# A change to a kernel

A Trainium2 kernel in raw Bass. Each change is traced through the code before it is run; then its result is given, and at the end why.

## The inputs

From the reference program:

~~~python
kernel_name = 'mk_early_fusion_d2_tok_img1024_r4_3d11f0'
~~~

The reference program's inputs, by name, type and shape:

~~~text
x: float32 [16, 3, 128, 128]
txt: float32 [16, 77, 256]
L0_tok_Wp: float32 [256, 768]
L0_tok_b: float32 [256]
L0_attn_Wq: float32 [256, 512]
L0_attn_Wkv: float32 [256, 1024]
L0_attn_Wo: float32 [512, 256]
L0_ffn_w_gate: float32 [256, 8]
L0_ffn_w_gate_up: float32 [8, 256, 2048]
L0_ffn_w_down: float32 [8, 1024, 256]
L1_attn_wq: float32 [256, 256]
L1_attn_wk: float32 [256, 256]
L1_attn_wv: float32 [256, 256]
L1_attn_wo_w: float32 [256, 256]
L1_attn_wo_b: float32 [256]
L1_ffn_attn_mask: bool [1024, 1024]
L1_ffn_Wg: float32 [256, 16]
L1_ffn_Wq: float32 [16, 256, 64]
L1_ffn_bq: float32 [16, 64]
L1_ffn_Wkv: float32 [16, 256, 128]
L1_ffn_bkv: float32 [16, 128]
L1_ffn_Wo: float32 [16, 64, 256]
L1_ffn_bo: float32 [256]
L1_ffn_ln_g: float32 [256]
L1_ffn_ln_b: float32 [256]
~~~

## The kernel

This version passes the check below. Parts that the changes do not touch are left out, as marked.

~~~python
import concourse.bass as bass
from concourse import mybir
from contextlib import ExitStack
IMAGES = 16
PATCHES = 64
TEXT = 77
SEQ = PATCHES + TEXT
D = 256
P = 128
KC = D // P
TILES = -(-IMAGES * SEQ // P)
ROWS = TILES * P
REST = SEQ - P
# ... lines 14 to 16 left out
H1, DH1 = 16, 16
V1 = DH1 + 1
HG = P // DH1
RQ = HG * REST
CH0 = INNER // P
KR = 32
# ... lines 23 to 35 left out
GT = TILES // GROUPS
HT = GT // 2
EXPW = KC * 2 * F + FK * D
# ... lines 39 to 60 left out
def fusion_kernel(nc, patches, txt, pos_table, row_vectors, w_tok, w_qkv0, w_o0, w_gate, w_gu, w_down,
                  w_qkv1, w_o1, rope, w_router, w_qkvf, b_qkvf, w_of, constants, out):
# ... lines 63 to 65 left out
    with ctx:
# ... lines 67 to 71 left out
        def over(name, buffer, at, width):
            return nc.alloc_sbuf_tensor_at(name, [P, width], f32, offset=starts[buffer] + 4 * at)[:, :]
# ... lines 74 to 79 left out
        v1_d = dram("v1_scratch", [ROWS, H1 * V1])
# ... lines 81 to 84 left out
        psum = ctx.enter_context(nc.psum_tensor("psum", [P, 8, 512], f32))
        const = sb("const", [P, C_WIDTH])
        ident = const[:, C_IDENT:C_IDENT + P]
        tri = const[:, C_TRI:C_TRI + P]
        blockones = const[:, C_BLOCK:C_BLOCK + P]
        headmask = const[:, C_HEAD:C_HEAD + 8]
# ... lines 91 to 108 left out
        wexp = sb("wexp", [P, 2 * EXPW])
# ... lines 110 to 118 left out
        work = sb("work", [P, 10024])
# ... lines 120 to 122 left out
        def S(name):
            if name not in sems:
                sems[name] = ctx.enter_context(nc.semaphore(name))
            return sems[name]
        def view(base, at, *shape):
            n = 1
            for x in shape:
                n *= x
            v = base[:, at:at + n]
            if len(shape) == 1:
                return v
            names = "abcd"[:len(shape)]
            return v.rearrange(f"p ({' '.join(names)}) -> p {' '.join(names)}", **dict(zip(names, shape)))
# ... lines 136 to 146 left out
        w0high = view(over("w0_high", "wexp", 0, KC * 3 * INNER), 0, KC, 3 * INNER)
        w0low = view(over("w0_low", "wexp", KC * 3 * INNER, KC * 3 * INNER), 0, KC, 3 * INNER)
# ... lines 149 to 200 left out
        wraw0 = view(wexp, 0, EXPW)
        whigh = over("w_high", "wexp", 0, 2 * EXPW)
# ... lines 203 to 205 left out
        yst = view(work, 8704, 2, D)
        yg = view(big, 0, 2, TILES, D)
        h0_img = h0_d[0:IMAGES * SEQ, :].rearrange("(b n) d -> b n d", n=SEQ)
        qkT1 = view(big, 2 * TILES * D, 4, ROWS)
        vst1 = view(work, 0, 2, H1, V1)
        rp = view(work, 544, 2, 3, P)
# ... lines 212 to 218 stand in the diff
        wr = view(wexp, 6016, 2, SEQ)
        wrT = view(wexp, 6298, 2, 2, RQ)
        avr = view(wexp, 6714, 2, HG, DH1)
        mr = view(wexp, 6970, 2)
        rr = view(wexp, 6972, 2)
        a1r = view(wexp, 6974, 2, 2, DH1)
        wts = view(big, 0, 2, 2, HG * SEQ)
        UNIT = 4 * SEQ
        FIRST_AT, LAST_AT = (0, UNIT + 4 * REST), (4 * P, UNIT)
        wT = view(big, 4512, 2, H1, P)
# ... lines 229 to 234 stand in the diff
        a1T_in = view(wexp, 7200, TILES, D)
        x3 = view(big, TILES * D, TILES, D)
        stg = view(work, 0, GT, 6)
        mvg = view(work, 40, GT, 2)
        rg = view(work, 56, GT)
        lg3 = view(work, 512, TILES, HF)
# ... lines 241 to 249 left out
        wf = view(wexp, 0, 2, KC, 3, 2 * DHF)
        wof = view(wexp, 1536, 2, D)
        bf = view(wexp, 2048, PAIRS, 3)
        hgp = view(wexp, 2072, 2, KC, 2, SEQ)
        qf = view(wexp, 3200, SEQ)
        kf = view(wexp, 3341, SEQ)
        vf = view(wexp, 10500, 2, SEQ)
        ef = view(wexp, 3623, SEQ)
        af = view(wexp, 3764, 2, SEQ)
        mf = view(wexp, 4046, 2)
        rf = view(wexp, 4048, 2)
        aofm = view(wexp, 4052, 2, 2, D)
        aofr = view(wexp, 5076, 2, 2, D)
# ... lines 263 to 270 left out
        def image_columns(x, c, lo, hi, b):
            return x.rearrange("p c (n i) -> p c n i", i=IMAGES)[:, c, lo:hi, ds(b, 1)].rearrange("p n o -> p (n o)")
        def image_rows(rows_d, lo, hi, b):
            return rows_d.rearrange("(n i) c -> n i c", i=IMAGES)[lo:hi, ds(b, 1), :]
# ... lines 275 to 281 left out
        DID = {name: n + 1 for n, name in enumerate((
# ... lines 283 to 287 left out
            "v1_ones",
# ... lines 289 to 297 left out
        def _(sp):
# ... lines 299 to 313 left out
            sp.dma_start(wrout_sb[:, :, :], w_router).then_inc(S("weights_ld"), 16)
# ... lines 315 to 323 left out
            sp.dma_start(wqkv1_sb, w_qkv1).then_inc(S("weights_ld"), 16)
            sp.dma_start(wo1_sb, w_o1).then_inc(S("weights_ld"), 16)
            sp.wait_ge(S("qkT_ready"), 2 * TILES + 2)
            for b in range(IMAGES):
# ... lines 328 to 331 left out
                sp.dma_start(vrest[:, s, :], v0_d[b * SEQ + P:b * SEQ + P + KR, :].unsqueeze(0).to_broadcast([CH0, KR, INNER])).then_inc(S(f"v0_ld{s}"), 16)
            sp.wait_ge(S("dve_did"), DID["tables_ready"])
# ... lines 334 to 339 left out
            for j in range(SLOT_TILES):
# ... lines 341 to 344 left out
                if j == 4:
                    sp.wait_ge(S("dve_did"), DID["moe_tok_ready"])
                    sp.dma_start(tok_d.rearrange("(t p) c -> p t c", p=P), tok[:, :, :]).then_inc(S("h2_st"), 16)
                if 4 <= j < 4 + GROUPS:
                    rows = slice((j - 4) * GT, (j - 3) * GT)
# ... lines 350 to 356 left out
            with sp.Fori(0, TILES // 2) as i:
                for s in range(2):
                    t = 2 * i + s
                    sp.wait_ge(S("qkr_ready"), t + 1)
                    sp.dma_start(rp[:, s, :, :], rope[:, ds(t, 1), :, :].rearrange("p o k n -> p (o k) n")).then_inc(S(f"rp_ld{s}"), 16)
# ... lines 362 to 364 left out
            with sp.Fori(0, IMAGES // 2) as i:
                for s in range(2):
                    b = 2 * i + s
                    sp.wait_ge(S("pv1_ps"), b + 1)
                    sp.dma_start(v1m[:, s, :, :], image_rows(v1_d, 0, P, b).rearrange("n o (h v) -> n (o h) v", h=H1)).then_inc(S(f"v1_ld{s}"), 16)
                    sp.dma_start(vraw[0:RQ, s, :], image_rows(v1_d, P, SEQ, b).rearrange("n o c -> o n c").to_broadcast([HG, REST, H1 * V1])).then_inc(S(f"v1_ld{s}"), 16)
# ... lines 371 to 374 left out
            for n, (lo, hi) in enumerate(A1_CHUNKS):
                sp.dma_start(a1T_in[:, lo:hi, :], ao1_d[lo * P:hi * P, :].rearrange("(t p) d -> p t d", p=P)).then_inc(S(f"aT_ld{n}"), 16)
# ... lines 377 to 407 left out
        def _(pool):
# ... lines 409 to 416 left out
            for n, (at, w_) in enumerate(((0, w_gu[0, :, 0:2048]), (2048, w_gu[0, :, 2048:4096]), (4096, w_down[0, :, :]))):
                pool.wait_ge(S("v0_ps"), 2 * n + 1)
                nc.gpsimd.dma_start(wraw0[:, at:at + 2048], w_).then_inc(S("wexp_ld"), 16)
# ... lines 420 to 426 left out
            pool.wait_ge(S("dve_did"), DID["tables_ready"])
            for e in range(1, EXPERTS):
                at = ((e + 1) % 2) * EXPW
# ... lines 430 to 434 left out
                nc.gpsimd.tensor_copy(f32r(whigh[:, at:at + EXPW]), wraw).then_inc(S("split"), 1)
                pool.wait_ge(S("split"), e + 3)
                nc.gpsimd.tensor_tensor(f32r(wlow[:, at:at + EXPW]), wraw, whigh[:, at:at + EXPW], ALU.subtract).then_inc(S("wexp_ready"), 1)
# ... lines 438 to 440 left out
            pool.wait_ge(S("h2_ld"), 32 * TILES)
            for s in range(2):
                pool.wait_ge(S(f"ys_st{s}"), 16 * ((SLOT_TILES + 1 - s) // 2 + 1))
            for t in range(TILES):
                if t >= RING:
# ... lines 446 to 451 stand in the diff
                for s in range(2):
                    b = 2 * i + s
# ... lines 454 to 465 stand in the diff
                    nc.gpsimd.tensor_tensor(vdiag[:, s, :, :, :], vraw[:, s, :].rearrange("p (g h v) -> p g h v", g=2, h=HG),
                                            restmask.unsqueeze(1).unsqueeze(3).to_broadcast([P, 2, HG, V1]), ALU.mult).then_inc(S("vdiag_ready"), 1)
            pool.wait_ge(S("xn1_ready"), TILES)
            nc.gpsimd.tensor_tensor(h[:, :, :], h[:, :, :], rowv[:, 1, :].unsqueeze(1).to_broadcast([P, TILES, D]), ALU.add).then_inc(S("pool_did"), 1)
            for g in range(GROUPS):
                pool.wait_ge(S("x3_ready"), (g + 1) * GT)
                nc.gpsimd.tensor_tensor(h[:, g * GT:(g + 1) * GT, :], h[:, g * GT:(g + 1) * GT, :], rowv[:, 4, :].unsqueeze(1).to_broadcast([P, GT, D]), ALU.add).then_inc(S("h3_ready"), 1)
# ... lines 473 to 483 left out
        def _(act):
# ... lines 485 to 505 left out
            nc.scalar.activation(f32r(w0high), wqkv_sb, ACT.Copy).then_inc(S("act_did"), 1)
# ... lines 507 to 510 left out
            def keep_qkT(t):
                for a in range(2):
                    act.wait_ge(S("qkT_ps"), 2 * t + a + 5)
                    nc.scalar.activation(qkT[:, 4 * a:4 * a + 4, ds(t * P, P)],
                                         psum[:, 6 + a, :].rearrange("p (k n) -> p k n", k=4), ACT.Copy).then_inc(S("qkT_ready"), 1)
            def keep_xT(t, s):
                act.wait_ge(S("xT_ps"), t + 1)
                nc.scalar.activation(f32r(xTh[:, s, :, :]), psum[:, 5, 0:D].rearrange("p (k n) -> p k n", k=KC), ACT.Copy).then_inc(S("xT_ready"), 1)
            def qkv_step(t, s, i, first=False, last=False):
# ... lines 520 to 523 left out
                nc.scalar.activation(vst[:, s, :], psum[:, 4, :], ACT.Copy).then_inc(S("v0_ready"), 1)
                if not first:
                    act.wait_ge(S("ssum_ready"), t)
                nc.scalar.activation(sq.rearrange("p (a n) -> p a n", a=2), psum[:, 2 * s:2 * s + 2, :], ACT.Square).then_inc(S("sq_ready"), 1)
                if not first:
# ... lines 529 to 532 left out
            qkv_step(0, 0, 0, first=True)
# ... lines 534 to 555 left out
            def keep_vs0(b):
# ... lines 557 to 559 left out
                nc.scalar.activation(vs[:, b % 2, :, :, :].rearrange("p c x n -> p c (x n)"), psum[:, 4:8, 0:2 * SEQ], ACT.Copy).then_inc(S("vs0_kept"), 1)
# ... lines 561 to 571 left out
            def keep_x2T(t, bank):
# ... lines 573 to 575 left out
                nc.scalar.activation(xT[:, :, :, :], psum[:, bank, :].rearrange("p (t k n) -> p t k n", t=2, k=KC), ACT.Copy).then_inc(S("rowsT_ready"), 2)
            def split_first(n):
                act.wait_ge(S("wexp_ld"), 16 * 3)
                w = slice(2048 * n, 2048 * n + 2048)
                nc.scalar.activation(f32r(whigh[:, EXPW:][:, w]), wraw0[:, w], ACT.Copy).then_inc(S("split"), 1)
# ... lines 581 to 598 left out
            act.wait_ge(S("dve_did"), DID["gmix_ready"])
# ... lines 600 to 606 left out
            def keep_xsT(j, s):
                act.wait_ge(S("xsT_ps"), j + 3)
                nc.scalar.activation(f32r(xTh[:, s, :, :]), psum[:, 6, 0:D].rearrange("p (k n) -> p k n", k=KC), ACT.Copy).then_inc(S("xsT_ready"), 1)
# ... lines 610 to 613 left out
            def keep_y(j, s, i):
                act.wait_ge(S("dn_ps"), 2 * j + 4)
                act.wait_ge(S(f"ys_st{s}"), 16 * (i + 1))
                nc.scalar.activation(yst[:, s, :], psum[:, 7, 0:D], ACT.Copy).then_inc(S("y_ready"), 1)
# ... lines 618 to 643 left out
            def keep_qkT1(t):
                act.wait_ge(S("qkT1_ps"), t + 3)
                nc.scalar.activation(qkT1[:, :, ds(t * P, P)], psum[:, 6, :].rearrange("p (k n) -> p k n", k=4), ACT.Copy).then_inc(S("qkT1_ready"), 1)
            def keep_x1T(t, s):
                act.wait_ge(S("rowsT_ps"), ROWS_X1 + t + 3)
                nc.scalar.activation(xT[:, s, :, :], psum[:, 5, 0:D].rearrange("p (k n) -> p k n", k=KC), ACT.Copy).then_inc(S("rowsT_ready"), 1)
            def qkv1_step(t):
# ... lines 651 to 655 left out
                act.wait_ge(S("dve_did"), DID["v1_ones"])
                nc.scalar.activation(vst1[:, s, :, 0:DH1], psum[:, 2 * s + 1, 0:D].rearrange("p (h v) -> p h v", h=H1), ACT.Copy).then_inc(S("v1_ready"), 1)
# ... lines 658 to 673 left out
            for s in range(2):
                act.sem_inc(S(f"a1_st{s}"), 16)
                act.sem_inc(S(f"a1r_st{s}"), 32)
            act.sem_inc(S("wT_ready"), 2)
            act.dma_start(ao1_d[IMAGES * SEQ:ROWS, :], zeros[0:ROWS - IMAGES * SEQ, :]).then_inc(S("zero_st"), 16)
            def exp1(b, s, u):
                act.wait_ge(S("s1_read"), 4 * b + u + 3)
# ... lines 681 to 692 stand in the diff
                    m = nc.scalar.activation(wr[0:RQ, g, :], psum[0:RQ, 7, g * SEQ:(g + 1) * SEQ], ACT.Exp, bias=mr[0:RQ, g:g + 1],
                                             scale=DH1 ** -0.5, accum_out=rr[0:RQ, g:g + 1])
                m.then_inc(S("wr_ready"), 1)
            def keep_wrT(b):
                act.wait_ge(S("wrT_ps"), b + 1)
                for n, rows in enumerate((P, REST)):
                    m = nc.scalar.activation(wrT[0:rows, n, :, :], psum[0:rows, 7, n * 2 * RQ:(n + 1) * 2 * RQ].rearrange("p (g i) -> p g i", g=2), ACT.Copy)
                m.then_inc(S("wrT_ready"), 1)
            def store_main(b, s):
                act.wait_ge(S("a1_ready"), b + 1)
                act.dma_start(image_rows(ao1_d, 0, P, b).rearrange("n o d -> n (o d)"), a1m[:, s, :, :].rearrange("p h v -> p (h v)")).then_inc(S(f"a1_st{s}"), 16)
            def store_rest(b, s):
                act.wait_ge(S("a1r_ready"), b + 2)
                for g in range(2):
                    act.dma_start(image_rows(ao1_d, P, SEQ, b)[:, :, g * P:(g + 1) * P].rearrange("q o (h d) -> (o h) q d", h=HG), a1r[0:RQ, s, g, :]).then_inc(S(f"a1r_st{s}"), 16)
            def image1_act(b, s, first=False, last=False):
                exp1(b, s, 1)
                keep_wT(b, s, 0)
# ... lines 711 to 721 stand in the diff
                keep_wrT(b)
                keep_wT(b, s, 3)
                keep_wT(b, s, 4)
            exp1(0, 0, 0)
            image1_act(0, 0, first=True)
            with act.Fori(0, IMAGES // 2 - 1) as i:
# ... lines 728 to 733 stand in the diff
                s = t % 2
                act.wait_ge(S("rowsT_ps"), ROWS_A1 + t + 3)
                if t >= 2:
                    act.wait_ge(S("product_ps"), PRODUCT_O1 + t + 1)
                nc.scalar.activation(xT[:, s, :, :], psum[:, s, 0:D].rearrange("p (k n) -> p k n", k=KC), ACT.Copy).then_inc(S("rowsT_ready"), 1)
            def root4(p_):
# ... lines 740 to 744 left out
            def keep_x3T(t):
# ... lines 746 to 749 left out
                nc.scalar.activation(x3T[:, s, :, :], psum[:, 5 + s, 0:D].rearrange("p (k n) -> p k n", k=KC), ACT.Copy).then_inc(S("xT_ready"), 1)
# ... lines 751 to 760 left out
            act.wait_ge(S("dve_did"), DID["lg3_ready"])
            nc.scalar.activation(lg3, lg3, ACT.Exp).then_inc(S("act_did"), 1)
            act.sem_inc(S("hgT_ready"), 4)
            with act.Fori(0, TILES // 2) as i:
                for s in range(2):
                    t = 2 * i + s
                    act.wait_ge(S("hg_ps"), t + 5)
                    for k in range(KC):
                        nc.scalar.activation(hgT[:, k, :, ds(t * GB, GB)].rearrange("p h b -> p b h"),
                                             psum[:, s, k * P:(k + 1) * P].rearrange("p (b h) -> p b h", b=GB), ACT.Copy).then_inc(S("hgT_ready"), 1)
# ... lines 771 to 773 left out
            def store_pair(p_):
# ... lines 775 to 777 left out
                act.dma_start(aof_bh[P:SEQ, 2 * p_:2 * p_ + 2, :], aofr[0:REST, s, :, :]).then_inc(S(f"aof_st{s}"), 16)
# ... lines 779 to 786 left out
            def root5(p_):
                act.wait_ge(S("ln_stats"), ROOT_5 + p_ + 1)
                at = 2 * p_ % GT
                nc.scalar.activation(rg[:, at:at + 2], mvg[:, at:at + 2, 1], ACT.Sqrt, bias=eps[:, :]).then_inc(S("ln_root"), 1)
# ... lines 791 to 802 left out
        def _(dve):
            c = Count()
            def step(ins):
                ins.then_inc(S("dve_step"), 1)
                dve.wait_ge(S("dve_step"), c.next())
            def root_tiles(lo, hi, n):
                for t in range(lo, hi):
                    m = nc.vector.bn_aggr(mv[:, t, :], st6[:, t, :])
                step(m)
                step(nc.vector.tensor_scalar(mv[:, lo:hi, 1], mv[:, lo:hi, 1], 1e-5, None, ALU.add))
                dve.sem_inc(S("ln_stats"), 1)
                dve.wait_ge(S("ln_root"), n)
                step(nc.vector.reciprocal(rstd[:, lo:hi], rstd[:, lo:hi]))
# ... lines 816 to 830 left out
            dve.sem_inc(S("dve_did"), 1)
# ... lines 832 to 846 left out
            def qk_step(t, s, ahead=2):
# ... lines 848 to 858 left out
                nc.vector.tensor_tensor(qkn[:, s, :].rearrange("p (g d) -> p g d", d=DH0),
                                        psum[:, 2 * s:2 * s + 2, :].rearrange("p a (g d) -> p (a g) d", d=DH0),
                                        snorm[:, s, :].unsqueeze(2).to_broadcast([P, 16, DH0]), ALU.mult).then_inc(S("qkn_ready"), 1)
# ... lines 862 to 993 left out
            step(nc.vector.tensor_tensor(cmp, total.unsqueeze(2).to_broadcast([P, EXPERTS, TILES]),
                                         q128.unsqueeze(1).to_broadcast([P, EXPERTS, TILES]), ALU.is_gt))
# ... lines 996 to 998 left out
            step(nc.vector.tensor_tensor(sum8, up_to, nt.unsqueeze(1).to_broadcast([P, EXPERTS, EXPERTS]), ALU.mult))
# ... lines 1000 to 1003 left out
            over_j = jm.unsqueeze(2).to_broadcast([P, SLOT_TILES, EXPERTS])
            step(nc.vector.tensor_tensor(cmpj, over_j, endf.unsqueeze(1).to_broadcast([P, SLOT_TILES, EXPERTS]), ALU.is_ge))
            step(nc.vector.tensor_reduce(ej, cmpj, X, ALU.add))
            step(nc.vector.tensor_scalar(moe_tab[:, 0, :], ej[0:1, :], 1.0, None, ALU.add))
            step(nc.vector.tensor_tensor(atj, cmpj, nt.unsqueeze(1).to_broadcast([P, SLOT_TILES, EXPERTS]), ALU.mult))
# ... lines 1009 to 1019 left out
            dve.sem_inc(S("dve_did"), 1)
            step(nc.vector.tensor_tensor(gmix, top2[:, :, 1], top2[:, :, 0], ALU.subtract))
            dve.sem_inc(S("dve_did"), 1)
            step(nc.vector.scalar_tensor_tensor(out=shiftf, in0=startf, scalar=float(P), in1=region, op0=ALU.mult, op1=ALU.subtract))
            step(nc.vector.tensor_tensor(to_ys, oh, shiftf.unsqueeze(1).unsqueeze(2).to_broadcast([P, TILES, 2, EXPERTS]), ALU.mult))
# ... lines 1025 to 1027 left out
            dve.sem_inc(S("dve_did"), 1)
# ... lines 1029 to 1032 left out
            dve.sem_inc(S("dve_did"), 1)
            dve.wait_ge(S("s0_ps"), 2 * IMAGES)
            for n in range(3):
                dve.wait_ge(S("split"), n + 1)
                w = slice(2048 * n, 2048 * n + 2048)
# ... lines 1038 to 1083 left out
            def scale1(p_):
                rows = slice(2 * p_, 2 * p_ + 2)
                dve.wait_ge(S("ln_root"), ROOT_3 + p_ + 1)
                step(nc.vector.reciprocal(rstd[:, rows], rstd[:, rows]))
                nc.vector.scalar_tensor_tensor(out=mv[:, rows, 0], in0=mv[:, rows, 0], scalar=-1.0, in1=rstd[:, rows],
                                               op0=ALU.mult, op1=ALU.mult).then_inc(S("scale_ready"), 1)
            dve.wait_ge(S("h2_ld"), 32 * TILES)
            combine_tile(0)
# ... lines 1092 to 1097 stand in the diff
            stats1(0)
            combine_tile(2)
            scale1(0)
            combine_tile(3)
            stats1(1)
            def rope_step(t):
# ... lines 1104 to 1108 left out
                nc.vector.tensor_tensor(ra, qk, rp[:, s, 0:2, :].unsqueeze(1).to_broadcast([P, 2, 2, P]), ALU.mult)
                step(nc.vector.tensor_tensor(rb, qk, rp[:, s, 1:3, :].unsqueeze(1).to_broadcast([P, 2, 2, P]), ALU.mult))
# ... lines 1111 to 1124 left out
            def less_max(b, s, u):
                base = 2 * (u % 2)
                dve.wait_ge(S("s1_ps"), 4 * b + u + 1)
                sc = psum[:, base:base + 2, 0:2 * SEQ].rearrange("p a (h j) -> p a h j", j=SEQ)
                best = max1[:, u % 2, :]
                step(nc.vector.tensor_reduce(best.rearrange("p (a h) -> p a h", a=2), sc, X, ALU.max))
                for at, lo, n in ((FIRST_AT[u % 2], 0, P), (LAST_AT[u % 2], P, REST)):
                    m = nc.vector.tensor_tensor(wts[:, s, u // 2, at:at + 4 * n].rearrange("p (a h j) -> p a h j", a=2, h=2), sc[:, :, :, lo:lo + n],
                                                best.rearrange("p (a h) -> p a h", a=2).unsqueeze(3).to_broadcast([P, 2, 2, n]), ALU.subtract)
                m.then_inc(S("s1_read"), 1)
            def max_rest(b):
                dve.wait_ge(S("sr_ps"), b + 3)
                step(nc.vector.tensor_reduce(mr[0:RQ, :], psum[0:RQ, 7, 0:2 * SEQ].rearrange("p (g j) -> p g j", g=2), X, ALU.max))
                nc.vector.tensor_scalar(mr[0:RQ, :], mr[0:RQ, :], -(DH1 ** -0.5), None, ALU.mult).then_inc(S("mr_ready"), 1)
            def divide_main(b, s, turn):
                dve.wait_ge(S("pv1_ps"), b + 3)
                dve.wait_ge(S(f"a1_st{s}"), 16 * (turn + 1))
                pv = psum[:, 6, 0:H1 * V1].rearrange("p (h v) -> p h v", v=V1)
                step(nc.vector.reciprocal(rs1, pv[:, :, DH1]))
                nc.vector.tensor_tensor(a1m[:, s, :, :], pv[:, :, 0:DH1], rs1.unsqueeze(2).to_broadcast([P, H1, DH1]), ALU.mult).then_inc(S("a1_ready"), 1)
            def divide_rest(b, s, turn):
                dve.wait_ge(S("avr_ps"), b + 1)
                dve.wait_ge(S(f"a1r_st{s}"), 32 * (turn + 1))
                step(nc.vector.reciprocal(rr[0:RQ, :], rr[0:RQ, :]))
                step(nc.vector.tensor_tensor(avr[0:RQ, :, :, :], psum[0:RQ, 7, 0:2 * P].rearrange("p (g h v) -> p g h v", g=2, h=HG),
                                             restmask[0:RQ, :].unsqueeze(1).unsqueeze(3).to_broadcast([RQ, 2, HG, DH1]), ALU.mult))
                step(nc.vector.tensor_reduce(a1r[0:RQ, s, :, :], avr[0:RQ, :, :, :].rearrange("p g h v -> p g v h"), X, ALU.add))
# ... lines 1152 to 1161 stand in the diff
                divide_rest(b, s, turn)
            less_max(0, 0, 0)
            less_max(0, 0, 1)
            image1_dve(0, 0, 0, first=True)
            with dve.Fori(0, IMAGES // 2 - 1) as i:
                c.enter(i, 18)
# ... lines 1168 to 1183 left out
            def scale3(p_):
                rows = slice(2 * p_, 2 * p_ + 2)
# ... lines 1186 to 1197 left out
            def over16(x):
                return x.unsqueeze(2).to_broadcast([P, TILES, HF])
# ... lines 1200 to 1202 left out
            dve.sem_inc(S("dve_did"), 1)
# ... lines 1204 to 1207 left out
            dve.sem_inc(S("dve_did"), 1)
            dve.wait_ge(S("pe_did"), PROBS_T)
            for rows, lo, n in ((P, 0, 2), (32, 2, 1)):
                def part(x):
                    return x[0:rows, lo * P:(lo + n) * P].rearrange("p (b s) -> p b s", s=IMAGES)
                nb = n * GB
                best = m3[0:rows, lo * GB:lo * GB + nb]
                over = best.unsqueeze(2).to_broadcast([rows, nb, IMAGES])
                images = iota[0:rows, :].unsqueeze(1).to_broadcast([rows, nb, IMAGES])
                step(nc.vector.tensor_copy(part(pT), psum[0:rows, 5, lo * P:(lo + n) * P].rearrange("p (b s) -> p b s", s=IMAGES)))
# ... lines 1218 to 1224 left out
            dve.sem_inc(S("dve_did"), 1)
# ... lines 1226 to 1228 left out
            def select_tile(t, s):
                dve.wait_ge(S("hg_ps"), t + 3)
                nc.vector.tensor_tensor(selb[:, s, :, :], sel[:, t, :].unsqueeze(1).to_broadcast([P, GB, HF]),
                                        headmask.unsqueeze(2).to_broadcast([P, GB, HF]), ALU.mult).then_inc(S("selb_ready"), 1)
# ... lines 1233 to 1268 left out
            def add_out_bias(p_):
                s = p_ % 2
                dve.wait_ge(S(f"aof_st{s}"), 32 * (p_ // 2 + 1))
                for n, (o_, rows, bank) in enumerate(((aofm, P, 4), (aofr, REST, 6))):
                    dve.wait_ge(S("aof_ps"), 2 * p_ + n + 5)
                    nc.vector.tensor_tensor(o_[0:rows, s, :, :], psum[0:rows, bank:bank + 2, 0:D],
                                            rowv[0:rows, 2, :].unsqueeze(1).to_broadcast([rows, 2, D]), ALU.add).then_inc(S("aof_ready"), 1)
# ... lines 1276 to 1293 left out
            def scale5(p_):
                rows = slice(2 * p_ % GT, 2 * p_ % GT + 2)
# ... lines 1296 to 1311 left out
        def _(pe):
# ... lines 1313 to 1323 left out
            pe.wait_ge(S("dve_did"), DID["w0low_ready"])
# ... lines 1325 to 1377 left out
            def weights_of(s, ch, r):
                at = r * 2 * SEQ + ch * SEQ if ch < 2 else Q0 + r * 3 * SEQ + (ch - 2) * SEQ
                return pm[:, s, at:at + SEQ]
            def rest_of(s, r, lo, n):
                at = Q0 + r * 3 * SEQ + 2 * SEQ
                return pm[lo:lo + n, s, at:at + SEQ]
            def values0(b):
# ... lines 1385 to 1389 left out
                for x in range(2):
                    for ch in range(CH0):
                        for r in range(2):
                            hd = 2 * ch + r
                            nc.tensor.matmul(psum[64 * r:64 * r + 64, 4 + ch, x * SEQ:(x + 1) * SEQ], ones[:, 0:DH0] if x else vm[:, s, hd * DH0:(hd + 1) * DH0],
                                             weights_of(s, ch, r), start=(x == 0), stop=False, skip_group_check=True)
                for x in range(2):
                    for ch in range(CH0):
                        for r in range(2):
                            hd, lo = 2 * ch + r, KR * ch
# ... lines 1400 to 1414 left out
            def gate_pair(t, bank, at=D):
                pe.wait_ge(S("rowsT_ready"), ROWS_X2 + t + 2)
                for x in range(2):
                    for k in range(KC):
                        m = nc.tensor.matmul(psum[:, bank, at + x * EXPERTS:at + (x + 1) * EXPERTS], xT[:, x, k, :], wgate_sb[:, k, :], start=(k == 0), stop=(k == KC - 1))
                    m.then_inc(S("gate_ps"), 1)
            def rank_tiles(t, n, bank, at=D + 16):
                pe.wait_ge(S("mask_ready"), t + n)
                o_ = psum[:, bank, at:at + n * EXPERTS]
# ... lines 1424 to 1466 left out
            def xsT_tile(j, s, i):
                pe.wait_ge(S(f"xsl_ld{s}"), 16 * (i + 1))
                pe.wait_ge(S("xTl_ready"), TILES + j + 2)
                for k in range(KC):
                    m = nc.tensor.transpose(psum[:, 6, k * P:(k + 1) * P], xsl[:, s, k * P:(k + 1) * P], ident)
                m.then_inc(S("xsT_ps"), 1)
            def gu_half(n, s, half, at):
                pe.wait_ge(S("hid_ready"), n + 1)
                for a in range(2):
                    for k in range(KC):
                        for n, (x_, w_) in enumerate(((xTh, whigh), (xTl, whigh), (xTh, wlow))):
                            m = nc.tensor.matmul(psum[:, 2 * half + a, :], f32r(x_[:, s, k, :]), f32r(w_[:, ds(at + k * 2 * F + a * F + half * 512, 512)]),
                                                 start=(k == 0 and n == 0), stop=(k == KC - 1 and n == 2))
                m.then_inc(S("gu_ps"), 1)
            def hidT_half(n, half):
                pe.wait_ge(S("hid_ready"), n + 3)
                pe.wait_ge(S("hidT_ready"), n + 1)
                for k in range(4):
                    m = nc.tensor.transpose(psum[:, 4 + half, k * P:(k + 1) * P], hid[:, half, k * P:(k + 1) * P], ident)
                m.then_inc(S("hidT_ps"), 1)
            def down_half(n, half, at):
                pe.wait_ge(S("hidT_ready"), n + 3)
                for k in range(4):
                    for n, (x_, w_) in enumerate(((hidTh, whigh), (hidTl, whigh), (hidTh, wlow))):
                        m = nc.tensor.matmul(psum[:, 7, 0:D], f32r(x_[:, half, k, :]), f32r(w_[:, ds(at + KC * 2 * F + (4 * half + k) * D, D)]),
                                             start=(half == 0 and k == 0 and n == 0), stop=(half == 1 and k == 3 and n == 2))
# ... lines 1493 to 1497 left out
            def expert_tile(j, s, i, ready, before, at, nxt=True, carry=True):
# ... lines 1499 to 1501 left out
                gu_half(2 * j, s, 0, at)
# ... lines 1503 to 1507 left out
                gu_half(2 * j + 1, s, 1, at)
# ... lines 1509 to 1512 left out
            pe.wait_ge(S("dve_did"), DID["tables_ready"])
            xsT_tile(0, 0, 0)
            xsT_tile(1, 1, 0)
            ready, first = expert_of(0), place_of(0)
            pe.wait_ge(S("xTl_ready"), TILES + 3)
            pe.wait_ge(S("wexp_ready"), ready)
            gu_half(0, 0, 0, first)
            gu_half(1, 0, 1, first)
            hidT_half(0, 0)
            LASTJ = SLOT_TILES - 1
            before, ready, at = first, expert_of(1), place_of(1)
            for j in range(1, SLOT_TILES):
                following = expert_tile(j, j % 2, (j + 1) // 2, ready, before, at, nxt=j < LASTJ)
                if following:
                    before, (ready, at) = at, following
            hidT_half(2 * LASTJ + 1, 1)
            pe.wait_ge(S("y_ready"), LASTJ + 2)
            down_half(2 * LASTJ, 0, at)
            down_half(2 * LASTJ + 1, 1, at)
            pe.wait_ge(S("weights_ld"), 16 * 5)
            pe.sem_inc(S("qkT1_ps"), 2)
            def qkT1_tile(t, s):
                pe.wait_ge(S("qkr_ready"), t + 3)
                pe.wait_ge(S("qkT1_ready"), t + 2)
                for k in range(4):
                    m = nc.tensor.transpose(psum[:, 6, k * P:(k + 1) * P], qkr[:, s, k, :], ident)
                m.then_inc(S("qkT1_ps"), 1)
            def x1T_tile(t, s):
                pe.wait_ge(S("xn1_ready"), t + 1)
                pe.wait_ge(S("rowsT_ready"), ROWS_X1 + t + 2)
                for k in range(KC):
                    m = nc.tensor.transpose(psum[:, 5, k * P:(k + 1) * P], xn[:, s, k * P:(k + 1) * P], ident)
                m.then_inc(S("rowsT_ps"), 1)
            def qkv1_tile(t, s, first=False, last=False):
# ... lines 1547 to 1555 left out
                if not first:
                    qkT1_tile(t - 1, 1 - s)
            x1T_tile(0, 0)
            qkv1_tile(0, 0, first=True)
# ... lines 1560 to 1562 left out
            qkv1_tile(TILES - 1, 1, last=True)
            qkT1_tile(TILES - 1, 1)
            pe.sem_inc(S("pv1_ps"), 2)
            pe.sem_inc(S("sr_ps"), 2)
            def scores1(b, s, u):
                if u == 0:
# ... lines 1569 to 1583 stand in the diff
                        m = nc.tensor.transpose(psum[:, bank, hd * P:(hd + 1) * P], wts[:, s, n // 2, at:at + P], ident)
                else:
# ... lines 1586 to 1596 stand in the diff
                m.then_inc(S("pv1_ps"), 1)
            def scores_rest(b, s):
                pe.wait_ge(S("a1r_ready"), b + 1)
                for g in range(2):
                    m = nc.tensor.matmul(psum[0:RQ, 7, g * SEQ:(g + 1) * SEQ], qblk[:, s, g, :], image_columns(qkT1, 2 + g, 0, SEQ, b), start=True, stop=True)
                m.then_inc(S("sr_ps"), 1)
            def transpose_rest(b):
                pe.wait_ge(S("wr_ready"), b + 1)
                for n, (rows, lo) in enumerate(((P, 0), (REST, P))):
                    for g in range(2):
                        m = nc.tensor.transpose(psum[0:rows, 7, (2 * n + g) * RQ:(2 * n + g + 1) * RQ], wr[0:RQ, g, lo:lo + rows], ident[0:RQ, 0:RQ])
                m.then_inc(S("wrT_ps"), 1)
            def values_rest(b, s):
                pe.wait_ge(S("wrT_ready"), b + 1)
                for g in range(2):
                    o_ = psum[0:RQ, 7, g * P:(g + 1) * P].rearrange("p (h v) -> p h v", h=HG)
                    nc.tensor.matmul(o_, wrT[:, 0, g, :], v1m[:, s, HG * g:HG * (g + 1), 0:DH1], start=True, stop=False)
                    m = nc.tensor.matmul(o_, wrT[0:REST, 1, g, :],
                                         vraw[0:REST, s, :].rearrange("p (h v) -> p h v", h=H1)[:, HG * g:HG * (g + 1), 0:DH1], start=False, stop=True)
                m.then_inc(S("avr_ps"), 1)
# ... lines 1617 to 1626 stand in the diff
                transpose1(b, s, 2)
                transpose_rest(b)
                if not last:
                    scores1(b + 1, 1 - s, 1)
                transpose1(b, s, 3)
                transpose1(b, s, 4)
                pe.wait_ge(S(f"v1_ld{s}"), 32 * (turn + 1))
                values_rest(b, s)
            scores1(0, 0, 0)
            scores1(0, 0, 1)
            image1(0, 0, 0, first=True)
            with pe.Fori(0, IMAGES // 2 - 1) as i:
# ... lines 1639 to 1645 stand in the diff
                for n, (lo, hi) in enumerate(A1_CHUNKS):
                    if t == lo:
                        pe.wait_ge(S(f"aT_ld{n}"), 16)
                if t >= 2:
                    pe.wait_ge(S("rowsT_ready"), ROWS_A1 + t + 1)
                for k in range(KC):
                    m = nc.tensor.transpose(psum[:, s, k * P:(k + 1) * P], a1T_in[:, t, k * P:(k + 1) * P], ident)
# ... lines 1653 to 1660 left out
            def x3T_tile(t):
# ... lines 1662 to 1665 left out
                for k in range(KC):
                    m = nc.tensor.transpose(psum[:, 5 + s, k * P:(k + 1) * P], x3[:, t, k * P:(k + 1) * P], ident)
# ... lines 1668 to 1683 left out
            pe.wait_ge(S("dve_did"), DID["pr3_ready"])
            pr3 = lg3.rearrange("p t e -> p (t e)")
            for n, cols in enumerate((P, P, 32)):
                m = nc.tensor.transpose(psum[0:cols, 5, n * P:(n + 1) * P], pr3[:, n * P:n * P + cols], ident)
            m.then_inc(S("pe_did"), 1)
            pe.wait_ge(S("dve_did"), DID["oT_ready"])
            for n, rows in enumerate((P, P, 32)):
                m = nc.tensor.transpose(psum[:, 6, n * P:n * P + rows], oT[0:rows, n * P:(n + 1) * P], ident[0:rows, 0:rows])
# ... lines 1692 to 1695 left out
            for t in range(TILES):
# ... lines 1697 to 1703 left out
                nc.tensor.transpose(psum[:, 2 + s, 0:P], selm, ident).then_inc(S("hg_ps"), 1)
# ... lines 1705 to 1715 left out
            def heads_out(p_):
# ... lines 1717 to 1720 left out
                for lo, n, bank in ((0, P, 4), (P, REST, 6)):
                    for r in range(2):
                        m = nc.tensor.matmul(psum[0:n, bank + r, 0:D], af[64 * r:64 * r + 64, s, lo:lo + n], wof[64 * r:64 * r + 64, s, :], start=True, stop=True)
# ... lines 1724 to 1734 left out
            for t in range(TILES):
                if t >= GT:
                    pe.wait_ge(S("y_read"), t - GT + 1)
                nc.tensor.matmul(psum[:, t % GT, 0:D], ident, x3[:, t, :], start=True, stop=False)
# ... lines 1739 to 1742 left out
def shape_constants():
    import numpy as np
    c = np.zeros((P, C_WIDTH), np.float32)
    r = np.arange(P)
    c[:, C_IDENT:C_IDENT + P] = np.eye(P)
    c[:, C_TRI:C_TRI + P] = r[:, None] < r[None, :]
    c[:, C_BLOCK:C_BLOCK + P] = r[:, None] // DHF == r[None, :] // DHF
    c[:, C_HEAD:C_HEAD + 8] = r[:, None] // 16 == np.arange(8)
    c[:, C_IOTA:C_IOTA + 16] = np.arange(16)
    c[:, C_TILE:C_TILE + SLOT_TILES] = np.arange(SLOT_TILES)
    c[:, C_Q128:C_Q128 + TILES] = P * np.arange(TILES)
    c[:, C_REST:C_REST + 8] = (r[:, None] // REST == np.arange(8))
    c[:, C_REGION:C_REGION + EXPERTS] = REGION * np.arange(EXPERTS)
    c[:, C_FIRST:C_FIRST + EXPERTS] = EXPERTS - np.arange(EXPERTS)
    c[:, C_UPTO:C_UPTO + EXPERTS * EXPERTS] = (np.arange(EXPERTS)[None, :] <= np.arange(EXPERTS)[:, None]).reshape(-1)
    grid = np.arange(8)
    hp, wp = (g.reshape(-1).astype(np.float32) for g in np.meshgrid(grid, grid, indexing="ij"))
    quarter = D // 4
    factor = np.float32(10000.0) ** (np.arange(quarter, dtype=np.float32) / quarter)
    a, b = hp[:, None] / factor, wp[:, None] / factor
    pos = np.concatenate([np.sin(a), np.cos(a), np.sin(b), np.cos(b)], -1).astype(np.float32)
    pos = np.concatenate([pos, pos])
    freqs = np.exp(np.arange(0, D, 2, dtype=np.float32) * np.float32(-np.log(10000.0) / D))
    ang = (np.arange(ROWS) // IMAGES).astype(np.float32)[:, None] * freqs
    cs = np.stack([np.cos(ang), np.sin(ang), np.cos(ang)], 1).astype(np.float32)
    rope = np.ascontiguousarray(cs.reshape(TILES, P, 3, P).transpose(1, 0, 2, 3))
    return c, pos, rope
def layouts(i):
    import numpy as np
    def chunks(w):
        return np.ascontiguousarray(w.reshape(-1, P, w.shape[-1]).transpose(1, 0, 2))
    i = {k: np.asarray(v) for k, v in i.items()}
    c, pos, rope = shape_constants()
# ... lines 1776 to 1782 stand in the diff
    qkvf = qkvf.reshape(PAIRS, 2, KC, P, 3, DHF).transpose(0, 3, 2, 4, 1, 5).reshape(PAIRS, P, KC * 3 * 2 * DHF)
    bf = np.stack([i["L1_ffn_bq"], i["L1_ffn_bkv"][:, :DHF], i["L1_ffn_bkv"][:, DHF:]], 1)
    bf = bf.reshape(PAIRS, 2, 3, DHF).transpose(1, 3, 0, 2).reshape(P, PAIRS * 3)
    rowv = np.stack([i["L0_tok_b"], i["L1_attn_wo_b"], i["L1_ffn_bo"], i["L1_ffn_ln_g"], i["L1_ffn_ln_b"]])
    gu = i["L0_ffn_w_gate_up"].reshape(EXPERTS, KC, P, 2 * F).transpose(0, 2, 1, 3)
    dn = i["L0_ffn_w_down"].reshape(EXPERTS, FK, P, D).transpose(0, 2, 1, 3)
    a = {
        "patches": x.transpose(2, 1, 0, 3), "txt": i["txt"], "pos_table": pos,
# ... lines 1791 to 1797 stand in the diff
def kernel(**inputs):
    import numpy as _np
    import concourse.bacc as _bacc
    from concourse import mybir as _mybir
    from concourse.bass_utils import run_bass_kernel_spmd as _run
# ... lines 1803 to 1812 left out
~~~

## The check

Each version is built for the chip and then run in the instruction-level simulator with its race detector on. The run must end, and the outputs must be finite and agree with the reference within bounds. A version can fail by a data race, a semaphore race, a deadlock, NaN or inf, wrong values, a read of memory that it has not written, or a refusal by the build. The simulator fills memory that was never written with NaN and refuses most reads of bytes that still belong to an earlier tile.

## Change 1, to the kernel above

~~~diff
--- before.py
+++ after.py
@@ -212,7 +212,9 @@
         ra = view(work, 1312, 2, 2, P)
         rb = view(work, 1824, 2, 2, P)
         qkr = view(work, 2336, 2, 4, P)
-        kblk = view(wexp, 0, 2, 2, HG, SEQ)
+        kblk = view(wexp, 0, 2, 2, HG // 2, SEQ)
+        quarter = view(wexp, 2256, HG // 2)
+        unit_mask = view(wexp, 2264, HG)
         vraw = view(wexp, 4512, 2, 2 * HG * V1)
         vdiag = view(wexp, 5056, 2, 2, HG, V1)
         qblk = view(wexp, 5600, 2, 2, RQ)
@@ -229,6 +231,8 @@
         wTr = view(big, 8608, 2, 2, P)
         q1 = view(work, 3360, 2, 2, P)
         v1m = view(work, 3924, 2, H1, V1)
+        vT = view(work, 0, 4, P)
+        strips = ident.rearrange("p (c d) -> p c d", c=4)[:, :, 0:V1]
         a1m = view(work, 5012, 2, H1, DH1)
         max1 = view(work, 6036, 2, 4)
         rs1 = view(work, 6052, H1)
@@ -446,6 +450,7 @@
                     pool.wait_ge(S("combined"), t - RING + 1)
                 for k in range(2):
                     nc.gpsimd.indirect_dma_start(yg[:, k, t, :], None, ys_d, bass.IndirectOffsetOnAxis(ys_slot[:, t, k:k + 1], 0)).then_inc(S(f"xs_st{t % RING}"), 16)
+            pool.wait_ge(S("dve_did"), DID["v1_ones"])
             pool.wait_ge(S("qkT1_ready"), TILES + 2)
             nc.gpsimd.memset(vraw, 0.0).then_inc(S("pool_did"), 1)
             with pool.Fori(0, IMAGES // 2) as i:
@@ -454,12 +459,12 @@
                     pool.wait_ge(S("sr_ps"), b + 1)
                     nc.gpsimd.tensor_copy(q1[:, s, :, :], qkT1.rearrange("p c (n i) -> p c n i", i=IMAGES)[:, 0:2, 0:P, ds(b, 1)].rearrange("p c n o -> p c (n o)"))
                     for g in range(2):
-                        nc.gpsimd.tensor_tensor(kblk[:, s, g, :, :], image_columns(qkT1, 2 + g, 0, SEQ, b).unsqueeze(1).to_broadcast([P, HG, SEQ]),
-                                                headmask.unsqueeze(2).to_broadcast([P, HG, SEQ]), ALU.mult)
+                        nc.gpsimd.tensor_tensor(kblk[:, s, g, :, :], image_columns(qkT1, 2 + g, 0, SEQ, b).unsqueeze(1).to_broadcast([P, HG // 2, SEQ]),
+                                                quarter.unsqueeze(2).to_broadcast([P, HG // 2, SEQ]), ALU.mult)
                     for g in range(2):
                         m = nc.gpsimd.tensor_tensor(qblk[:, s, g, :].rearrange("p (h i) -> p h i", h=HG),
                                                     image_columns(qkT1, g, P, SEQ, b).unsqueeze(1).to_broadcast([P, HG, REST]),
-                                                    headmask.unsqueeze(2).to_broadcast([P, HG, REST]), ALU.mult)
+                                                    unit_mask.unsqueeze(2).to_broadcast([P, HG, REST]), ALU.mult)
                     m.then_inc(S("q1_ready"), 1)
                     pool.wait_ge(S(f"v1_ld{s}"), 32 * (i + 1))
                     pool.wait_ge(S("pv1_ps"), b + 1)
@@ -681,12 +686,17 @@
                 w = wts[:, s, u // 2, (u % 2) * UNIT:(u % 2 + 1) * UNIT]
                 nc.scalar.activation(w, w, ACT.Exp, scale=DH1 ** -0.5).then_inc(S("p1_ready"), 1)
             def keep_wT(b, s, n):
-                act.wait_ge(S("wT_ps"), 5 * b + n + 1)
+                at = 6 * b + (n + 1 if n else 0)
+                act.wait_ge(S("wT_ps"), at + 1)
+                bank = 4 + (n + 1 if n else 0) % 2
                 if n < 4:
-                    m = nc.scalar.activation(wT[:, s, 4 * n:4 * n + 4, :], psum[:, 4 + (5 * s + n) % 2, :].rearrange("p (h i) -> p h i", h=4), ACT.Copy)
+                    m = nc.scalar.activation(wT[:, s, 4 * n:4 * n + 4, :], psum[:, bank, :].rearrange("p (h i) -> p h i", h=4), ACT.Copy)
                 else:
-                    m = nc.scalar.activation(wTr[0:RQ, s, :, :], psum[0:RQ, 4 + (5 * s + n) % 2, 0:2 * P].rearrange("p (g i) -> p g i", g=2), ACT.Copy)
+                    m = nc.scalar.activation(wTr[0:RQ, s, :, :], psum[0:RQ, bank, 0:2 * P].rearrange("p (g i) -> p g i", g=2), ACT.Copy)
                 m.then_inc(S("wT_ready"), 1)
+            def keep_vT(b):
+                act.wait_ge(S("wT_ps"), 6 * b + 2)
+                nc.scalar.activation(vT, psum[:, 5, :].rearrange("p (c i) -> p c i", c=4), ACT.Copy).then_inc(S("wT_ready"), 1)
             def exp_rest(b):
                 act.wait_ge(S("mr_ready"), b + 1)
                 for g in range(2):
@@ -711,11 +721,15 @@
                 if not first:
                     store_rest(b - 1, 1 - s)
                 exp1(b, s, 2)
+                if first:
+                    act.sem_inc(S("wT_ready"), 1)
+                else:
+                    keep_vT(b)
                 keep_wT(b, s, 1)
+                exp1(b, s, 3)
+                exp_rest(b)
                 if not first:
                     store_main(b - 1, 1 - s)
-                exp1(b, s, 3)
-                exp_rest(b)
                 keep_wT(b, s, 2)
                 if not last:
                     exp1(b + 1, 1 - s, 0)
@@ -728,6 +742,8 @@
                 image1_act(2 * i + 1, 1)
                 image1_act(2 * i + 2, 0)
             image1_act(IMAGES - 1, 1, last=True)
+            act.wait_ge(S("wT_ps"), 6 * IMAGES + 1)
+            nc.scalar.activation(vT, psum[:, 4, :].rearrange("p (c i) -> p c i", c=4), ACT.Copy).then_inc(S("wT_ready"), 1)
             store_rest(IMAGES - 1, 1)
             store_main(IMAGES - 1, 1)
             def keep_a1T(t):
@@ -1092,6 +1108,8 @@
             for s in range(2):
                 m = nc.vector.memset(vst1[:, s, :, DH1:V1], 1.0)
             step(m)
+            step(nc.vector.tensor_tensor(quarter, headmask[:, 0:HG // 2], headmask[:, HG // 2:HG], ALU.add))
+            step(nc.vector.tensor_copy(unit_mask.rearrange("p (u a h) -> p u a h", u=2, a=2), headmask.rearrange("p (a u h) -> p u a h", a=2, u=2)))
             dve.sem_inc(S("dve_did"), 1)
             dve.sem_inc(S("qkr_ready"), 2)
             combine_tile(1)
@@ -1152,10 +1170,10 @@
                 nc.vector.tensor_tensor(a1r[0:RQ, s, :, :], a1r[0:RQ, s, :, :], rr[0:RQ, :].unsqueeze(2).to_broadcast([RQ, 2, DH1]), ALU.mult).then_inc(S("a1r_ready"), 1)
             def image1_dve(b, s, turn, first=False, last=False):
                 less_max(b, s, 2)
+                less_max(b, s, 3)
+                max_rest(b)
                 if not first:
                     divide_main(b - 1, 1 - s, turn if s else turn - 1)
-                less_max(b, s, 3)
-                max_rest(b)
                 if not last:
                     less_max(b + 1, 1 - s, 0)
                     less_max(b + 1, 1 - s, 1)
@@ -1569,15 +1587,15 @@
                     pe.wait_ge(S("q1_ready"), b + 1)
                 pe.wait_ge(S("s1_read"), 4 * b + u + 1)
                 for r in range(2):
-                    lo = 4 * (u % 2) + 2 * r
-                    m = nc.tensor.matmul(psum[:, 2 * (u % 2) + r, 0:2 * SEQ], q1[:, s, u // 2, :],
-                                         kblk[:, s, u // 2, lo:lo + 2, :].rearrange("p h j -> p (h j)"), start=True, stop=True)
+                    half = slice(64 * r, 64 * r + 64)
+                    m = nc.tensor.matmul(psum[:, 2 * (u % 2) + r, 0:2 * SEQ], q1[half, s, u // 2, :],
+                                         kblk[half, s, u // 2, 2 * (u % 2):2 * (u % 2) + 2, :].rearrange("p h j -> p (h j)"), start=True, stop=True)
                 m.then_inc(S("s1_ps"), 1)
             def transpose1(b, s, n):
                 if n < 4:
                     pe.wait_ge(S("p1_ready"), 4 * b + n + 1)
-                pe.wait_ge(S("wT_ready"), 5 * b + n + 1)
-                bank = 4 + (5 * s + n) % 2
+                pe.wait_ge(S("wT_ready"), 6 * b + (n + 1 if n else 0) + 1)
+                bank = 4 + (n + 1 if n else 0) % 2
                 if n < 4:
                     for hd in range(4):
                         at = FIRST_AT[n % 2] + hd * P
@@ -1586,11 +1604,16 @@
                     for g in range(2):
                         m = nc.tensor.transpose(psum[0:RQ, bank, g * P:(g + 1) * P], wts[:, s, g, LAST_AT[0]:LAST_AT[0] + RQ], ident)
                 m.then_inc(S("wT_ps"), 1)
-            def values1(b, s):
-                pe.wait_ge(S("wT_ready"), 5 * b + 7)
+            def values1(s, bank):
+                for hd in range(H1):
+                    c, quad = hd % 4, hd // 4
+                    m = nc.tensor.matmul(psum[KR * c:KR * c + V1, bank, quad * P:(quad + 1) * P], v1m[:, s, hd, :], wT[:, s, hd, :], start=True, stop=True)
+                m.then_inc(S("wT_ps"), 1)
+            def select1(b, s):
                 pe.wait_ge(S("vdiag_ready"), b + 1)
-                for hd in range(H1):
-                    nc.tensor.matmul(psum[:, 6, hd * V1:(hd + 1) * V1], wT[:, s, hd, :], v1m[:, s, hd, :], start=(hd == 0), stop=False, skip_group_check=True)
+                for quad in range(4):
+                    nc.tensor.matmul(psum[:, 6, quad * 4 * V1:(quad + 1) * 4 * V1].rearrange("p (c v) -> p c v", c=4), vT[:, quad, :], strips,
+                                     start=(quad == 0), stop=False, skip_group_check=True)
                 for g in range(2):
                     m = nc.tensor.matmul(psum[:, 6, g * HG * V1:(g + 1) * HG * V1], wTr[0:RQ, s, g, :],
                                          vdiag[0:RQ, s, g, :, :].rearrange("p h v -> p (h v)"), start=False, stop=(g == 1), skip_group_check=True)
@@ -1617,10 +1640,16 @@
             def image1(b, s, turn, first=False, last=False):
                 scores1(b, s, 2)
                 transpose1(b, s, 0)
-                if not first:
-                    values1(b - 1, 1 - s)
+                if first:
+                    pe.sem_inc(S("wT_ps"), 1)
+                else:
+                    pe.wait_ge(S("wT_ready"), 6 * b + 2)
+                    values1(1 - s, 5)
                 scores1(b, s, 3)
                 transpose1(b, s, 1)
+                if not first:
+                    pe.wait_ge(S("wT_ready"), 6 * b + 4)
+                    select1(b - 1, 1 - s)
                 scores_rest(b, s)
                 if not last:
                     scores1(b + 1, 1 - s, 0)
@@ -1639,7 +1668,10 @@
                 image1(2 * i + 1, 1, i)
                 image1(2 * i + 2, 0, i + 1)
             image1(IMAGES - 1, 1, IMAGES // 2 - 1, last=True)
-            values1(IMAGES - 1, 1)
+            pe.wait_ge(S("wT_ready"), 6 * IMAGES + 2)
+            values1(1, 4)
+            pe.wait_ge(S("wT_ready"), 6 * IMAGES + 3)
+            select1(IMAGES - 1, 1)
             pe.wait_ge(S("weights_ld"), 16 * 5)
             def a1T_tile(t):
                 s = t % 2
@@ -1776,7 +1808,8 @@
     x = i["x"].reshape(IMAGES, 3, 8, 16, 8, 16).transpose(1, 3, 5, 0, 2, 4).reshape(PK, P, 8, P)
     wp = i["L0_tok_Wp"].reshape(D, 16, 16, 3).transpose(3, 1, 2, 0).reshape(768, D)
     even_odd = np.concatenate([np.arange(0, D, 2), np.arange(1, D, 2)])
-    qkv1 = np.concatenate([i["L1_attn_wq"][even_odd].T, i["L1_attn_wk"][even_odd].T, i["L1_attn_wv"].T], 1)
+    by_unit = np.arange(D).reshape(2, 2, 2, 2, DH1).transpose(0, 2, 1, 3, 4).reshape(D)
+    qkv1 = np.concatenate([i["L1_attn_wq"][even_odd].T, i["L1_attn_wk"][even_odd].T, i["L1_attn_wv"][by_unit].T], 1)
     wq = i["L1_ffn_Wq"]
     wkv = i["L1_ffn_Wkv"]
     qkvf = np.stack([wq, wkv[..., :DHF], wkv[..., DHF:]], 2)
@@ -1791,7 +1824,7 @@
         "row_vectors": np.broadcast_to(rowv, (P, 5, D)), "w_tok": chunks(wp),
         "w_qkv0": chunks(np.concatenate([i["L0_attn_Wq"], i["L0_attn_Wkv"]], 1)), "w_o0": chunks(i["L0_attn_Wo"]),
         "w_gate": chunks(i["L0_ffn_w_gate"]), "w_gu": gu.reshape(EXPERTS, P, KC * 2 * F), "w_down": dn.reshape(EXPERTS, P, FK * D),
-        "w_qkv1": chunks(qkv1), "w_o1": chunks(i["L1_attn_wo_w"].T), "rope": rope, "w_router": chunks(i["L1_ffn_Wg"]),
+        "w_qkv1": chunks(qkv1), "w_o1": chunks(i["L1_attn_wo_w"].T[by_unit]), "rope": rope, "w_router": chunks(i["L1_ffn_Wg"]),
         "w_qkvf": qkvf, "b_qkvf": bf, "w_of": i["L1_ffn_Wo"].reshape(PAIRS, P, D), "constants": c,
     }
     return {k: np.ascontiguousarray(v) for k, v in a.items()}
~~~

### Trace

1. Hunks in order.
 - Views: `kblk` shrinks to wexp 0..2256; `quarter` takes 2256..2260 and `unit_mask` 2264..2272.
 - `vT` takes work 0..512; `strips` is a view of `ident`.
 - Pool gains a `v1_ones` wait, and its masks become `quarter` and `unit_mask`.
 - Act: `keep_wT` counts six per image on banks 4 and 5. `keep_vT` is new, a `sem_inc(wT_ready, 1)` serves the first image, `store_main` moves later, and a final vT copy reads bank 4.
 - DVE builds the two masks; `divide_main` moves after `max_rest`.
 - PE: scores use K=64 halves. `values1` writes 17-row strips into bank 5 (4 at the end), `select1` writes bank 6, and a `sem_inc(wT_ps, 1)` serves the first image.
 - Host: `by_unit` permutes the V columns and the w_o1 rows.

2. Do the heads still match? `quarter` column h is 1 for p//16 equal to h or h+4. Half r of `kblk` column 2*(u%2)+h therefore holds head 4r+2(u%2)+h. `less_max` lays scores out as (a h) with a=r, so position (g,u,a,h) holds original head (g,a,u,h). `by_unit` reshapes as (g,a,u,h,d) and transposes to (g,u,a,h,d), which is the same map. `unit_mask` applies it to `qblk`, and `.T[by_unit]` reorders the w_o1 rows. The values agree.

3. Operand legality. Score matmuls have K=64 at partitions 0 and 64 on both operands and write banks 2*(u%2)+r, so the two row tiles never share a bank. In `values1`, M=17 starts at PSUM partition 0, 32, 64 or 96; the Trainium skill's TensorE page lists those as the column tile starts. N is 128, and four quads fill one 512-column bank. `select1` has K=128, M=128, N=68, and 4*68 = 272 = 16*17 columns.

4. Does `keep_vT` read rows 17..31 of a quadrant, which `values1` never writes? Yes. At b=1 bank 5 was fully written by image 0's `transpose1(…, 2)`, all 128 partitions and 512 columns. For the last copy, bank 4 was filled by n=3. The stale rows are finite and meet zeros of `strips`, so they add nothing. `start=(quad == 0)` clears bank 6's bits; quads 1..3 overwrite, and the `wTr` products then add.

5. Overlays. `vT` covers `vst1`. Its first write follows PE's `values1`, which follows image 0's wait on `v1_ld0`; that load reads `v1_d`. The waits between the v1 stores and that load are in lines left out. The masks lie where w_high was. DVE writes them after `combine_tile(0)`, whose body is left out; Pool gathers begin only after all `ys_st` counts, by which time PE has finished the down products. Pool reads the masks after its new `v1_ones` wait, and `dve_did` follows the waited `step` calls.

6. Bank 6 after the move of `divide_main`: can `select1(b)` overwrite values DVE still reads? It follows `transpose1(b+1, …, 1)`, which waits `p1_ready` 4(b+1)+2. That comes from `less_max(b+1, …, 1)`, behind `divide_main(b-1)` on DVE's strict FIFO. For b=15, Act's `store_main(14)` has already waited on `a1_ready` 15 before its final vT copy, which `select1` waits for.

7. Deadlock, middle image b. `values1` needs wT_ready 6b+2, the copies through n=4 of b-1. `select1` needs 6b+4, hence `keep_vT`, which Act reaches before `exp_rest` and `store_main`. DVE's `max_rest` needs `scores_rest(b)`, after `select1`, and Act's `exp_rest` follows that. `vdiag` for b-1 needs pv1_ps at b, reached by the initial 2 plus b-2 selections. No cycle. DVE steps per image are 4+1+1+3 = 9, so `c.enter(i, 18)` holds.

8. Steady semaphore counts. Indices 0..5 are n=0, vT, n=1, 2, 3, 4 on banks 4,5,4,5,4,5. Each fill waits for 6b+index+1 with 2 initial, so the previous copy from its bank is done. The final index 96 uses bank 4 and waits 98, stricter than needed.

9. The first image replaces index 1 by bare increments. On PE:
 `transpose1(b, s, 0)` ends in `m.then_inc(S("wT_ps"), 1)`, then `pe.sem_inc(S("wT_ps"), 1)` follows at once. Act's `keep_wT(0, 0, 0)` waits for wT_ps ≥ 1. Can the bare increment meet that wait? The PSUM page of the Trainium skill says a sequencer-only semaphore operation waits for earlier instructions to be dispatched, not completed. Nothing between the two lines waits for the transpose. So wT_ps can become 1 while the four transposes into bank 4 are in flight, and Act would then copy bank 4 while PE writes it.

10. Could another wait save Act? Before it comes `exp1(0, 0, 1)`, whose printed wait is on `s1_read`. That wait and its exp concern scores and `wts`, and neither waits for the transpose into bank 4.

11. The mirror on Act: `keep_wT(0,0,0)` increments wT_ready on completion, and after `exp1(b, s, 2)` comes `act.sem_inc(S("wT_ready"), 1)`. PE's `transpose1(0, 0, 1)` waits for 0+2+1 = 3 into bank 4. The value is 2, and either the copy's increment or the bare one makes 3. `exp1(0,0,2)` waits on `s1_read`, which does not involve that copy. Act's FIFO orders datapath work, not a sequencer increment behind it.

12. Do the older bare increments have this form? `act.sem_inc(S("wT_ready"), 2)` and `pe.sem_inc(S("pv1_ps"), 2)` prime a semaphore before the group's work. The DVE ones printed on `dve_did` and `ln_stats` follow a `step`, which waits for completion. The two new ones follow unfinished increments of the same semaphore, so the earlier pattern does not cover them.

13. Weighing. The mapping, bank rotation, overlays and waits in the steady loop close. The fault is in image 0: a wait for 1 on wT_ps that the transpose or the bare increment can meet, with the mirror on wT_ready. The forecast is a semaphore race at that first wait. The doubt is whether the simulator treats a bare increment as ordered behind its engine's earlier completions; if it does, the version would pass.

Verdict before the run: it fails with a semaphore race (chance of passing: 39 in 100).

### Result

The version failed with a semaphore race.

~~~text
SemaphoreRace: Activation (I-3071) waits for semaphore $221 wT_ps >= 1, which can be met by PE (I-17316) (incremented it to 1) and also by PE (I-17317) (incremented it to 2): on hardware the wait may pass after either.
~~~

## Trying a fix

Step 9 found this, and step 11 its mirror: I-3071 is `keep_wT(0, 0, 0)` waiting for `wT_ps` 1, I-17316 likely its transpose, I-17317 likely the bare increment. The increments on `wT_ps` and `wT_ready` must each follow the completion they pass; waiting on the same semaphore supplies that.

~~~diff
--- before.py
+++ after.py
@@ -723,4 +723,5 @@
                 exp1(b, s, 2)
                 if first:
+                    act.wait_ge(S("wT_ready"), 3)
                     act.sem_inc(S("wT_ready"), 1)
                 else:
@@ -1642,4 +1643,5 @@
                 transpose1(b, s, 0)
                 if first:
+                    pe.wait_ge(S("wT_ps"), 1)
                     pe.sem_inc(S("wT_ps"), 1)
                 else:
~~~

PE now adds its increment only after the transpose has made `wT_ps` 1, and Act adds its own only after the first copy has raised the primed 2 to 3. Both are thus ordered after the increments counted. Totals stay six per image, and each new wait needs only earlier work of its own engine, so no cycle forms. What remains is a fault the race hid, most likely at the `vT` overlay or the masks, whose neighbouring waits are left out. Chance of passing: 79 in 100.

The patched version passed the check.

The two waits order both bare increments behind completed work, and the pass shows that no second fault that the check would find hid behind the first. The patch cures the fault. In image 0, PE and Act each wait once for their own transpose or copy. The change stays whole. The `wT_ready` wait was not tested alone, and the patched version was not run on a chip.

## Why change 1 failed

The deciding rule is on the Trainium skill's PSUM page: a sequencer-only increment waits for earlier instructions to be dispatched, not completed. Before the change, image 0 had five counts like every other, each `wT_ps` increment came from a transpose, and the only bare increment of `wT_ready` was the initial 2, made before the group's work. A chip could be harmed: Act could read bank 4 while PE writes it, which that page calls a collision with wrong data (not run).

The trace in hindsight. The forecast was right. Step 9 decided it, with the right lines, the right wait of 1 and the right rule; step 10 found no other protection.

Step 12's "follow a `step`" rests on left-out lines for several `dve_did` increments, and step 5's ordering rests partly on the unprinted body of `combine_tile`.

The result settles the doubt in step 13: the check does not treat the bare increment as ordered behind the transpose's completion. The mirror in step 11 recounts correctly, though the message does not report it. The patched version orders both bare increments, and its pass supports the steady-state counts of steps 7 and 8, which it keeps.

To carry over. When a change fills a skipped first-trip count with a bare `sem_inc`, check whether an earlier increment of the same semaphore may still be attached to unfinished work and whether some wait could be met by either. A wait by the filler's engine for the count that the earlier increment makes, placed before the filler, orders the two. The filler is also safe where it is ordered after the wait that must not count it.
